# Start-up of the first batch: constant rows, split of the first projection tile, plan order and placement of the max units

A Trainium2 kernel in raw Bass, reviewed for correctness before it was run.

## The reference

~~~python
import numpy as np
import jax
import jax.numpy as jnp
def _softmax(x, axis=-1):
    return jax.nn.softmax(x, axis=axis)
def _gelu(x):
    return jax.nn.gelu(x, approximate=True)
def _silu(x):
    return jax.nn.silu(x)
def _sigmoid(x):
    return jax.nn.sigmoid(x)
def _layernorm(x, axis=-1, eps=1e-05):
    m = jnp.mean(x, axis=axis, keepdims=True)
    v = jnp.var(x, axis=axis, keepdims=True)
    return (x - m) / jnp.sqrt(v + eps)
def _scatter_add(tgt, idx, src, axis=0):
    return tgt.at[idx].add(src)
def _segment_sum(src, seg, n):
    return jax.ops.segment_sum(src, seg, n)
kernel_name = 'mk_sandwich_d1_jaxref_r4_0dc602'
def setup_inputs(seed: int=0):
    np.random.seed(seed)
    _w = jnp.asarray
    def _L0_attn_setup():
        import jax, jax.numpy as jnp
        import numpy as np
        D_MODEL = 256
        NUM_HEADS = 16
        D_K = D_MODEL // NUM_HEADS
        B, S = (4, 512)
        key = jax.random.key(seed)
        k1, k2, k3 = jax.random.split(key, 3)
        x = jax.random.normal(k1, (B, S, D_MODEL), dtype=jnp.float32)
        w_qkv = jax.random.normal(k2, (3, NUM_HEADS, D_K, D_MODEL), dtype=jnp.float32) / np.sqrt(D_MODEL)
        w_o = jax.random.normal(k3, (D_MODEL, D_MODEL), dtype=jnp.float32) / np.sqrt(D_MODEL)
        return {'x': x, 'w_qkv': w_qkv, 'w_o': w_o}
    _L0_attn_in = _L0_attn_setup()
    def _L0_ffn_setup():
        import jax, jax.numpy as jnp
        import numpy as np
        D_MODEL, D_FF, RANK = (256, 1024, 64)
        B, S = (4, 1024)
        key = jax.random.key(seed)
        ks = jax.random.split(key, 7)
        return {'x': jax.random.normal(ks[0], (B, S, D_MODEL), dtype=jnp.float32), 'U1': jax.random.normal(ks[1], (D_MODEL, RANK), dtype=jnp.float32) * 0.02, 'V1': jax.random.normal(ks[2], (RANK, D_FF), dtype=jnp.float32) * 0.02, 'b1': jnp.zeros((D_FF,), dtype=jnp.float32), 'U2': jax.random.normal(ks[3], (D_FF, RANK), dtype=jnp.float32) * 0.02, 'V2': jax.random.normal(ks[4], (RANK, D_MODEL), dtype=jnp.float32) * 0.02, 'b2': jnp.zeros((D_MODEL,), dtype=jnp.float32)}
    _L0_ffn_in = _L0_ffn_setup()
    _d = {'L0_attn_x': _L0_attn_in['x'], 'L0_attn_w_qkv': _L0_attn_in['w_qkv'], 'L0_attn_w_o': _L0_attn_in['w_o'], 'L0_ffn_U1': _L0_ffn_in['U1'], 'L0_ffn_V1': _L0_ffn_in['V1'], 'L0_ffn_b1': _L0_ffn_in['b1'], 'L0_ffn_U2': _L0_ffn_in['U2'], 'L0_ffn_V2': _L0_ffn_in['V2'], 'L0_ffn_b2': _L0_ffn_in['b2']}
    _x0 = _d['L0_attn_x']
    _d['L0_attn_x'] = jax.random.normal(jax.random.fold_in(jax.random.key(seed), 1), (8, 1024, 256), dtype=_x0.dtype)
    del _x0
    return _d
def reference(L0_attn_x, L0_attn_w_qkv, L0_attn_w_o, L0_ffn_U1, L0_ffn_V1, L0_ffn_b1, L0_ffn_U2, L0_ffn_V2, L0_ffn_b2):
    def _L0_attn_ref(x, w_qkv, w_o):
        import jax, jax.numpy as jnp
        import numpy as np
        D_MODEL = 256
        NUM_HEADS = 16
        D_K = D_MODEL // NUM_HEADS
        B, S = (4, 512)
        seq_len = x.shape[-2]
        d_k = w_qkv.shape[-2]
        qkv = jnp.einsum('bsm,qhkm->qbhsk', x, w_qkv)
        Q, K, V = (qkv[0], qkv[1], qkv[2])
        scores = jnp.einsum('bhsk,bhtk->bhst', Q, K) / jnp.sqrt(jnp.asarray(d_k, x.dtype))
        causal = jnp.tril(jnp.ones((seq_len, seq_len), dtype=bool))
        scores = jnp.where(causal, scores, -jnp.inf)
        probs = jax.nn.softmax(scores, axis=-1)
        attn = jnp.einsum('bhst,bhtk->bhsk', probs, V)
        b, h, s, k = attn.shape
        attn_cat = jnp.transpose(attn, (0, 2, 1, 3)).reshape(b, s, h * k)
        return jnp.einsum('bsd,md->bsm', attn_cat, w_o)
    def _L0_ffn_ref(x, U1, V1, b1, U2, V2, b2):
        import jax, jax.numpy as jnp
        import numpy as np
        D_MODEL, D_FF, RANK = (256, 1024, 64)
        B, S = (4, 1024)
        P = jnp.einsum('bsd,dr->bsr', x, U1)
        H = jax.nn.gelu(jnp.einsum('bsr,rf->bsf', P, V1) + b1)
        Q = jnp.einsum('bsf,fr->bsr', H, U2)
        return jnp.einsum('bsr,rd->bsd', Q, V2) + b2
    x = L0_attn_x
    x = x + _layernorm(_L0_attn_ref(_layernorm(x, axis=-1), L0_attn_w_qkv, L0_attn_w_o), axis=-1)
    x = x + _layernorm(_L0_ffn_ref(_layernorm(x, axis=-1), L0_ffn_U1, L0_ffn_V1, L0_ffn_b1, L0_ffn_U2, L0_ffn_V2, L0_ffn_b2), axis=-1)
    return x
_drawn_inputs = setup_inputs
def setup_inputs(seed=0):
    import zlib
    import numpy as np
    out = dict(_drawn_inputs(seed))
    spreads = {'L0_ffn_b1': (0.0, 0.1), 'L0_ffn_b2': (0.0, 0.1)}
    factors = {'L0_ffn_U1': 3.59, 'L0_ffn_V1': 3.605}
    for name, (base, spread) in spreads.items():
        noise = np.random.default_rng([zlib.crc32(name.encode()), seed]).standard_normal(out[name].shape)
        drawn = base * np.exp(spread * noise) if base else spread * noise
        out[name] = jnp.asarray(drawn.astype(out[name].dtype))
    for name, factor in factors.items():
        out[name] = (out[name] * factor).astype(out[name].dtype)
    return out
~~~

## The kernel before

This version passed the check below.

Parts that the change does not touch are left out, as marked.

~~~python
from contextlib import ExitStack
import concourse.bass as bass
from concourse import mybir
F32 = mybir.dt.float32
BF16 = mybir.dt.bfloat16
ALU = mybir.AluOpType
ACT = mybir.ActivationFunctionType
P = 128
DK = 16
QUAD = 4
CH = 512
EPS = 1e-5
NEG = -3.0e38
Q_STACK = (0, 1, 2, 0, 1, 0)
K_STACK = (0, 0, 0, 1, 1, 2)
STACK = len(Q_STACK) * DK
RING = 3
LAG = 2
MAX_RING = 2
ST_RING = 3
M_STEP = 9
EARLY = 8
PIECES = {"qk": 2, "v": 2, "wo": 2, "low": 2, "back": 4, "xT": 2, "attT": 2, "x2T": 2, "o": 2}
JOBS = ("xT", "qk", "v", "m", "o", "attT", "wo", "x2T", "low", "hid", "back", "res")
NUMBERED = ("load_in", "spill", "stack", "stats", "root", "norm", "add")
def build(nc, x, w_qkv_t, w_o_t, u1, v1, b1_t, u2, v2, b2, ident_in, out):
    B, S, D = x.shape
    H = D // DK
    RANK = u1.shape[1]
    FF = v1.shape[1]
    NT = S // P
    NC = S // CH
    TC = CH // P
    KD = D // P
    NF = FF // P
    NQ = H // QUAD
    VW = DK + 1
    STEPS = [(c, kt) for c in range(NC) for kt in [*range(TC * c, TC * (c + 1)), *range(TC * c)]]
    NS = len(STEPS)
    TOTAL = NQ * NS
# ... lines 41 to 44 left out
    def diagonal(k):
        c, kt = STEPS[k]
        return kt >= TC * c
    def keys(i, kc):
        return min((i + 1) * P - kc * CH, CH)
    def first_step(k):
        return k == 0 or STEPS[k - 1][0] != STEPS[k][0]
    def last_step(k):
        return k == NS - 1 or STEPS[k + 1][0] != STEPS[k][0]
    def units(r, g):
        return [("max", r, g, i, j, kc) for i in range(NT) for j in range(QUAD) for kc in range(i // TC + 1)]
    NU = len(units(0, 0))
    def columns(item):
        if item[0] in ("scores", "pv"):
            n = width(item[2] % NS)[1]
            return n if item[0] == "scores" else 2 * n
        kind = item[2] if item[0] == "piece" else item[0]
        return {"xT": 2, "x2T": 2, "attT": 2, "o": 2, "qk": 8, "v": 8, "wo": 8, "m": 1, "low": 8, "hid": 4,
                "back": 8 + 8, "res": 4}.get(kind, 0) * CH // PIECES.get(kind, 1)
    def tiles(kind, n, r, c):
        t = [(kind, n, r, tt) for tt in range(TC * c, TC * (c + 1))]
        return t[:TC // 2], t[TC // 2:]
    def way_in(put, r, t):
        for c in range(NC):
            put(t, 0, ("load_in", c, r))
            for slot, kind in ((1, "stats"), (3, "norm")):
                for half in range(2):
                    put(t + slot + c, half, *tiles(kind, 0, r, c)[half])
            put(t + 2 + c, 1, ("root", 0, r, c))
        for slot, half, c, kt in ((7, 1, 0, 0), (8, 0, 0, 1), (8, 1, 1, 0), (9, 0, 1, 1)):
            put(t + slot, half, ("xT", r, c, kt))
        for slot, half, *job in ((10, 0, 0, 0, 0), (11, 0, 0, 0, 1), (20, 0, 0, 1, 0), (20, 0, 0, 1, 1),
                                 (22, 0, 1, 0, 0), (26, 0, 1, 0, 1), (32, 0, 1, 1, 0), (32, 0, 1, 1, 1)):
            put(t + slot, half, ("qk", r, *job))
        for w, slot in enumerate((38, 40, 41, 43)):
            put(t + slot, 0, ("v", r, w))
# ... lines 81 to 117 left out
    def last_way_out(put, r, t):
        put(t - 7, 0, ("load_res", r))
        for c, at in ((0, t - 5), (1, t + 3)):
# ... lines 121 to 123 left out
            put(at + 1, 1, ("wo", r, 2 * c + 1))
            layernorm(put, 1, r, c, at + 2)
            layernorm(put, 2, r, c, at + 6)
            low_rank(put, r, c, [at + 8 + n for n in (1, 2, 2, 2, 2, 2, 2, 2, 2, 2, 3)])
            layernorm(put, 3, r, c, at + 12)
            put(at + 16, 1, ("store", r, c))
    def make_plan(first, count, last):
        slots = {}
        def put(slot, half, *items):
            slots.setdefault(slot, ([], []))[half].extend(items)
        start = 10 if first else 0
        if first:
            for c in range(NC):
                put(0, 0, ("load_in", c, 0))
                put(0, 0, *sum(tiles("stats", 0, 0, c), []), ("root", 0, 0, c))
            for c in range(NC):
                put(1, 0, *sum(tiles("norm", 0, 0, c), []))
            put(1, 1, ("constants",))
            put(2, 0, *[("xT", 0, c, kt) for c in range(NC) for kt in range(KD)])
            put(3, 0, *[("qk", 0, 0, which, c) for which in range(2) for c in range(NC)])
            put(4, 0, ("spill", 0, 0), ("spill", 1, 0), ("stack", 0, 0), ("stack", 1, 0))
            put(4, 1, *[("qk", 0, 1, which, c) for which in range(2) for c in range(NC)])
            put(4, 1, ("spill", 2, 0), ("spill", 3, 0), ("stack", 2, 0))
            put(5, 0, ("v", 0, 0), ("v", 0, 1))
            put(6, 0, *units(0, 0), ("m", 0, 0), ("rows", 0, 0))
            put(7, 0, ("v", 0, 2), ("v", 0, 3))
        for r in range(count):
            t = start + TOTAL * r
            put(t + 1, 1, ("stack", NQ - 1, r))
            if not first or r:
                way_out(put, r - 1, t)
            if not last or r < count - 1:
                way_in(put, r + 1, t)
            for g in range(NQ):
                put(t + NS * g + 6, 0, ("o", r, g, 0))
                put(t + NS * (g + 1) + 2, 1 if g == 0 else 0, ("o", r, g, 1))
                nr, ng = (r, g + 1) if g < NQ - 1 else (r + 1, 0)
                if nr < count or not last:
                    put(t + NS * g + M_STEP, 0, ("m", nr, ng), ("rows", nr, ng))
        end = start + TOTAL * count
        if last:
            last_way_out(put, count - 1, end)
        plan = []
        for t in range(max([*slots, end + LAG]) + 1):
            r, s = divmod(t - start, TOTAL)
# ... lines 169 to 181 left out
            else:
                here += pv + acc + middle + ending
            plan.append(here)
        plan = [piece for here in plan for item in here
                for piece in [("piece", n, *item) for n in range(PIECES.get(item[0], 1) - 1)] + [item]]
        ends = [n for n, item in enumerate(plan) if item[0] == "m"]
        begin = 0
        if first:
            begin = ends.pop(0) + 1
        mixed = plan[:begin]
        early = 0 if first else EARLY
        for end in ends + ([] if last else [len(plan)]):
            if end < len(plan):
                todo = units(*plan[end][1:])[early:]
            else:
                todo = units(count, 1)[:EARLY]
            early = 0
            share = sum(keys(u[3], u[5]) for u in todo) / max(sum(columns(i) for i in plan[begin:end]), 1)
            passed = placed = 0
            for item in plan[begin:end]:
                mixed.append(item)
                passed += columns(item)
                while todo and placed + keys(todo[0][3], todo[0][5]) / 2 < passed * share:
                    placed += keys(todo[0][3], todo[0][5])
                    mixed.append(todo.pop(0))
            mixed += todo
            begin = end
        return mixed + plan[begin:]
    ctx = ExitStack()
    def sb(name, shape, dt=F32):
        return ctx.enter_context(nc.sbuf_tensor(name, shape, dt))
    sems = []
    def sem(name):
        s = ctx.enter_context(nc.semaphore(name))
        sems.append(s)
        return s
    with ctx:
        wqkv = sb("wqkv", [P, KD, 3 * D])
# ... lines 220 to 244 left out
        x2T = sb("x2T", [P, KD, CH])
        hid = sb("hid", [P, NF, CH])
        backT = sb("backT", [2 * RANK, CH])
        lowT = backT[0:RANK, :]
        attT = hid[:, :, :].rearrange("p f n -> p (f n)")[:, 0:KD * S].rearrange("p (k n) -> p k n", k=KD)
        bst = sb("bst", [P, 4, NT, 6])
        mv = sb("mv", [P, 4, NT, 2])
        rstd = sb("rstd", [P, 4, NT])
        ps_max = ctx.enter_context(nc.psum_tensor("ps_max", [P, MAX_RING, CH], F32))
        ps_st = ctx.enter_context(nc.psum_tensor("ps_st", [P, ST_RING, CH], F32))
        ps_pv = ctx.enter_context(nc.psum_tensor("ps_pv", [P, CH], F32))
        ps_side = ctx.enter_context(nc.psum_tensor("ps_side", [P, 2, CH], F32))
        ident_loaded = sem("ident_loaded")
        w_loaded = sem("w_loaded")
        rest_loaded = sem("rest_loaded")
        mask_zero = sem("mask_zero")
        mask_set = sem("mask_set")
        k_ones = sem("k_ones")
        q_zeros = sem("q_zeros")
        in_loaded = [sem(f"in_loaded{c}") for c in range(NC)]
        res_loaded = sem("res_loaded")
        max_full = sem("max_full")
        max_read = sem("max_read")
        st_full = sem("st_full")
        exp_done = sem("exp_done")
        masked = sem("masked")
        pv_done = sem("pv_done")
        acc_read = sem("acc_read")
        side_full = sem("side_full")
        side_free = [sem(f"side_free{n}") for n in range(2)]
        gelu_done = sem("gelu_done")
        high_done = sem("high_done")
        split_done = sem("split_done")
        spilled = [sem(f"spilled{n}") for n in range(4)]
        stats_done = [sem(f"stats_done{n}") for n in range(4)]
# ... lines 280 to 289 left out
        scratch = nc.dram_tensor("parts_scratch", [2, 2, P, 3, S], BF16, kind="Internal").ap()
        STACK_DMAS = 2 * len(Q_STACK)
        ROWS_DMAS = 2
        def block(base, odd, first, count, last):
            plan = make_plan(first, count, last)
            order, seen = {}, {}
            for item in plan:
                stream = item[:2] if item[0] in NUMBERED + ("piece",) else "job" if item[0] in JOBS else item[0]
                order[item] = seen.get(stream, 0)
                seen[stream] = order[item] + 1
            of_kind = {}
            kinds = {}
            for item in plan:
                of_kind[item] = kinds.get(item[0], 0)
                kinds[item[0]] = of_kind[item] + 1
            splits = {job: n for n, job in enumerate(i for i in plan if i[0] in ("qk", "m"))}
            def await_item(eng, semaphore, item, per=1):
                if item in order:
                    eng.wait_ge(semaphore, per * (order[item] + 1))
            def after(eng, *job):
                if job in order:
                    n = order[job]
                    eng.wait_ge(side_free[n % 2], n // 2 + 1)
            def bank(n):
                return ps_side[:, n % 2, :]
            def batch(tensor, r):
                return tensor[base + r] if isinstance(base, int) else tensor[bass.ds(base + r, 1)][0]
            def voff(r):
                return (odd + r) % 2
            def pe_program(pe):
                def scores_for_max(r, g, i, j, kc):
                    u = order["max", r, g, i, j, kc]
                    if (i, j, kc) == (0, 0, 0):
                        await_item(pe, stacked[g], ("stack", g, r), 16 * STACK_DMAS)
                    if u >= MAX_RING:
                        pe.wait_ge(max_read, u - MAX_RING + 1)
                    n = keys(i, kc)
                    nc.tensor.matmul(ps_max[:, u % MAX_RING, 0:n], qst[0:STACK, g, j, i * P:(i + 1) * P],
                                     kst[0:STACK, g, j, kc * CH:kc * CH + n], start=True, stop=True).then_inc(max_full, 1)
                def scores(r, s, j):
                    g, k = divmod(s, NS)
                    c, kt = STEPS[k]
                    q0, n = width(k)
                    u = order["scores", r, s, j]
                    if first and u == 0:
                        pe.wait_ge(k_ones, 1)
                        pe.wait_ge(q_zeros, 1)
                    if k == 0 and j == 0:
                        await_item(pe, rows_set, ("rows", r, g), 16 * ROWS_DMAS)
                    if u >= ST_RING:
                        pe.wait_ge(exp_done, u - ST_RING + 1)
                    nc.tensor.matmul(ps_st[:, u % ST_RING, 0:n], kst[:, g, j, kt * P:(kt + 1) * P],
                                     qst[:, g, j, q0:q0 + n], start=True, stop=True).then_inc(st_full, 1)
                def times_v(r, s):
                    g, k = divmod(s, NS)
                    c, kt = STEPS[k]
                    q0, n = width(k)
                    slot = order["pv", r, s]
                    pe.wait_ge(exp_done, QUAD * (slot + 1))
                    if diagonal(k):
                        await_item(pe, masked, ("mask", r, s))
                    if first_step(k) and order["acc", r, g, c]:
                        pe.wait_ge(acc_read, order["acc", r, g, c])
                    if g == 0:
                        after(pe, "v", r, kt // 2)
                    for j in range(QUAD):
                        h = QUAD * g + j
                        mm = nc.tensor.matmul(ps_pv[32 * j:32 * j + 32, q0 - c * CH:q0 - c * CH + n],
                                              vaug[:, voff(r), kt, h * VW:h * VW + 32], prob[:, slot % RING, j, 0:n],
                                              start=first_step(k), stop=last_step(k))
                    mm.then_inc(pv_done, 1)
                def job(piece, what, r, *a):
                    n = order[(what, r, *a)]
                    begun = piece == 0
                    if n >= 2 and begun:
                        pe.wait_ge(side_free[n % 2], n // 2)
                    ps = bank(n)
                    if what in ("xT", "attT", "x2T"):
# ... lines 368 to 371 left out
                        elif what == "xT":
                            if first and of_kind[("xT", r, c, kt)] == 0:
                                pe.wait_ge(ident_loaded, 16)
                            await_item(pe, norm_done[0], ("norm", 0, r, TC * (c + 1) - 1))
                        elif what == "x2T":
                            await_item(pe, norm_done[2], ("norm", 2, r, TC * (c + 1) - 1))
                        else:
                            after(pe, "o", r, NQ - 1, c)
# ... lines 380 to 382 left out
                    elif what == "qk":
                        tile, which, c = a
                        if first and begun and of_kind[("qk", r, *a)] == 0:
                            pe.wait_ge(w_loaded, 16)
                        for kt in range(KD) if begun else ():
                            after(pe, "xT", r, c, kt)
# ... lines 389 to 402 left out
                    elif what == "m":
                        await_item(pe, max_read, units(r, *a)[-1])
                        mm = nc.tensor.transpose(ps[0:QUAD * NT, 0:P], rmax[:, :], ident[:, :])
                    elif what == "o":
                        g, c = a
                        if begun:
                            await_item(pe, acc_read, ("acc", r, g, c))
                        for t in (2 * piece, 2 * piece + 1):
                            mm = nc.tensor.transpose(ps[:, t * P:(t + 1) * P],
# ... lines 412 to 423 left out
                    elif what == "back":
# ... lines 425 to 427 left out
                        if begun:
                            await_item(pe, gelu_done, ("gelu", r, c))
                        for f in (2 * piece, 2 * piece + 1):
                            h = RANK * (f % 2)
# ... lines 432 to 453 left out
            def act_program(act):
                def exponentials(r, s, j):
                    _, n = width(s % NS)
                    slot, u = order["pv", r, s], order["scores", r, s, j]
                    if slot >= RING and j == 0:
                        act.wait_ge(pv_done, slot - RING + 1)
                    act.wait_ge(st_full, u + 1)
                    nc.scalar.activation(prob[:, slot % RING, j, 0:n], ps_st[:, u % ST_RING, 0:n], ACT.Exp,
                                         scale=float(DK) ** -0.5).then_inc(exp_done, 1)
                def outputs(r, g, c):
                    s = NS * g + [k for k in range(NS) if STEPS[k][0] == c][-1]
                    await_item(act, pv_done, ("pv", r, s))
                    former = order["acc", r, g, c] - 1
                    if former >= 0:
                        await_item(act, side_full, ("o", *[i for i in plan if i[0] == "acc"][former][1:]))
                    nc.scalar.activation(oacc[:, :], ps_pv[:, :], ACT.Copy).then_inc(acc_read, 1)
                def job(what, r, *a):
# ... lines 471 to 474 left out
                    if what in ("xT", "attT", "x2T"):
                        c, kt = a
                        dst, c0 = {"xT": (xnT, c * CH), "attT": (attT, c * CH), "x2T": (x2T, 0)}[what]
                        nc.scalar.activation(dst[:, kt, c0:c0 + CH], bank(n), ACT.Copy).then_inc(side_free[n % 2], 1)
                    elif what == "qk":
                        tile, which, c = a
                        await_item(act, spilled[which if tile else 2 + which],
                                   ("spill", which, r) if tile else ("spill", 2 + which, r - 1), 16)
                        nc.scalar.activation(parts[:, which, 0, c * CH:(c + 1) * CH], bank(n),
                                             ACT.Copy).then_inc(high_done, 1)
                    elif what == "v":
                        w, = a
                        nc.scalar.activation(
                            vaug[:, voff(r), 2 * w:2 * w + 2, 0:H * VW]
                            .rearrange("p t (h e) -> p t h e", e=VW)[:, :, :, 0:DK],
                            bank(n).rearrange("p (t h e) -> p t h e", t=2, e=DK), ACT.Copy).then_inc(side_free[n % 2], 1)
                    elif what == "wo":
                        w, = a
# ... lines 493 to 528 left out
            def dve_program(dve):
                steps = 0
                def step(ins):
                    nonlocal steps
                    steps += 1
                    ins.then_inc(dve_step, 1)
                    return steps
                def maxima(r, g, i, j, kc):
                    u = order["max", r, g, i, j, kc]
                    if first and u == 0:
                        dve.wait_ge(mask_set, 1)
                    dve.wait_ge(max_full, u + 1)
                    if kc:
                        dve.wait_ge(max_read, u)
                    n = keys(i, kc)
                    m0 = (NT - 1 - i) * P + kc * CH
                    bank, row = ps_max[:, u % MAX_RING, 0:n], rmax[:, j * NT + i:j * NT + i + 1]
                    nc.vector.tensor_tensor_reduce(
                        out=bank, in0=bank, in1=mask[:, m0:m0 + n], scale=1.0, scalar=row if kc else NEG,
                        op0=ALU.add, op1=ALU.max, accum_out=row).then_inc(max_read, 1)
                def statistics(n, r, t):
                    c = t // TC
                    if n == 0:
                        await_item(dve, in_loaded[c], ("load_in", c, r), 16)
                        src = xin
                    elif n == 1:
                        after(dve, "wo", r, t // 2)
                        src = y
                    elif n == 2:
                        await_item(dve, added[1], ("add", 1, r, t))
                        src = xres
                    else:
                        after(dve, "res", r, c, t % TC // 2)
                        src = y
                    at = step(nc.vector.bn_stats(bst[:, n, t, :], src[:, t, :]))
                    if t % TC == TC - 1:
                        dve.wait_ge(dve_step, at)
                        for tt in range(t - TC + 1, t + 1):
                            ins = nc.vector.bn_aggr(mv[:, n, tt, :], bst[:, n, tt, :])
                            if tt < t:
                                step(ins)
                        ins.then_inc(stats_done[n], 1)
                def normalise(n, r, t):
                    await_item(dve, root_done[n], ("root", n, r, t // TC))
                    src = {0: xin, 1: y, 2: xres, 3: y}[n]
                    dst = xin if n == 0 else y
                    nc.vector.tensor_scalar(dst[:, t, :], src[:, t, :], mv[:, n, t, 0:1],
                                            rstd[:, n, t:t + 1], ALU.subtract, ALU.mult).then_inc(norm_done[n], 1)
                def constants():
                    at = step(nc.vector.memset(kst[STACK:P, :, :, :].rearrange("p a b c -> p (a b c)").bitcast(F32), 0.0))
                    nc.vector.memset(vaug[:, :, :, H * VW:], 0.0)
                    nc.vector.memset(vaug[:, :, :, 0:H * VW].rearrange("p u t (h e) -> p (u t) h e", e=VW)[:, :, :, DK], 1.0)
                    dve.wait_ge(dve_step, at)
                    nc.vector.memset(kst[STACK:STACK + 2, :, :, :], 1.0).then_inc(k_ones, 1)
                def job(what, r, *a):
                    n = order[(what, r, *a)]
                    if what == "qk":
                        tile, which, c = a
                        dve.wait_ge(high_done, splits[("qk", r, *a)] + 1)
                        m = of_kind[("qk", r, *a)]
                        if m >= 2:
                            dve.wait_ge(split_done, m - 1)
                        nc.vector.tensor_tensor(rest[:, m % 2, :], bank(n), parts[:, which, 0, c * CH:(c + 1) * CH],
                                                ALU.subtract).then_inc(side_free[n % 2], 1)
                    elif what == "m":
                        dve.wait_ge(high_done, splits[("m", r, *a)] + 1)
                        nc.vector.scalar_tensor_tensor(
                            out=mrow[:, 1, :], in0=bank(n)[0:QUAD * NT, 0:P], scalar=-1.0,
                            in1=mrow[:, 0, :], op0=ALU.mult, op1=ALU.subtract).then_inc(side_free[n % 2], 1)
                    elif what == "o":
                        g, c = a
                        dve.wait_ge(side_full, n + 1)
                        parted = bank(n).rearrange("p (t j e) -> p t j e", t=TC, e=32)
                        at = step(nc.vector.reciprocal(rden[:, c, :, :], parted[:, :, :, DK]))
                        if g == 0:
                            for kt in range(KD):
                                await_item(dve, side_full, ("attT", r - 1, c, kt))
                        dve.wait_ge(dve_step, at)
                        nc.vector.tensor_tensor(
                            att[:, TC * c:TC * (c + 1), g * QUAD * DK:(g + 1) * QUAD * DK]
                            .rearrange("p t (j e) -> p t j e", e=DK),
                            parted[:, :, :, 0:DK], rden[:, c, :, :].unsqueeze(3).to_broadcast([P, TC, QUAD, DK]),
                            ALU.mult).then_inc(side_free[n % 2], 1)
                    elif what == "res":
                        c, w = a
                        dve.wait_ge(side_full, n + 1)
                        t0 = TC * c + 2 * w
                        nc.vector.tensor_tensor(y[:, t0:t0 + 2, :], bank(n).rearrange("p (t d) -> p t d", t=2),
                                                b2s[:, :].unsqueeze(1).to_broadcast([P, 2, D]),
                                                ALU.add).then_inc(side_free[n % 2], 1)
                for item in plan:
                    if item[0] == "max":
                        maxima(*item[1:])
                    elif item[0] == "stats":
                        statistics(*item[1:])
                    elif item[0] == "norm":
                        normalise(*item[1:])
                    elif item[0] == "constants":
                        constants()
                    elif item[0] in JOBS:
                        job(*item)
            def pool_program(pool):
                steps = 0
                def step(ins):
                    nonlocal steps
                    steps += 1
                    ins.then_inc(pool_step, 1)
                    return steps
                def mask_diagonal(r, s):
                    slot = order["pv", r, s]
                    pool.wait_ge(exp_done, QUAD * (slot + 1))
                    tile = prob[:, slot % RING, :, 0:P]
                    nc.gpsimd.affine_select(out=tile, in_=tile, compare_op=ALU.is_ge, fill=0.0, base=0,
                                            pattern=[[0, QUAD], [1, P]], channel_multiplier=-1).then_inc(masked, 1)
                def inverse_root(n, r, c):
                    pool.wait_ge(stats_done[n], order["root", n, r, c] + 1)
                    sl = slice(TC * c, TC * (c + 1))
                    k = step(nc.gpsimd.tensor_scalar(rstd[:, n, sl], mv[:, n, sl, 1], EPS, None, ALU.add))
                    pool.wait_ge(pool_step, k)
                    nc.gpsimd.tensor_tensor(out=rstd[:, n, sl], in0=rstd[:, n, sl], in1=mhalf[:, :],
                                            op=ALU.pow).then_inc(root_done[n], 1)
                def add_residual(n, r, t):
                    if n == 1:
                        await_item(pool, res_loaded, ("load_res", r), 16)
                    dst = xres if n == 1 else y
                    await_item(pool, norm_done[n], ("norm", n, r, t))
                    nc.gpsimd.tensor_tensor(out=dst[:, t, :], in0=y[:, t, :], in1=xres[:, t, :],
                                            op=ALU.add).then_inc(added[n], 1)
                def split(r, tile, which, c):
                    after(pool, "qk", r, tile, which, c)
                    src = rest[:, of_kind["qk", r, tile, which, c] % 2, :]
                    sl = slice(c * CH, (c + 1) * CH)
                    k = step(nc.gpsimd.tensor_copy(parts[:, which, 1, sl], src))
                    pool.wait_ge(pool_step, k)
                    nc.gpsimd.tensor_tensor(out=parts[:, which, 2, sl], in0=src, in1=parts[:, which, 1, sl],
                                            op=ALU.subtract).then_inc(split_done, 1)
                if first:
                    k = step(nc.gpsimd.memset(mhalf[:, :], -0.5))
                    nc.gpsimd.memset(mask[:, :], 0.0).then_inc(mask_zero, 1)
                    pool.wait_ge(mask_zero, 1)
                    tri = mask[:, S - P:S]
                    nc.gpsimd.affine_select(out=tri, in_=tri, compare_op=ALU.is_ge, fill=NEG, base=0,
                                            pattern=[[-1, P]], channel_multiplier=1).then_inc(mask_set, 1)
                    pool.wait_ge(pool_step, k)
                for item in plan:
                    if item[0] == "mask":
                        mask_diagonal(*item[1:])
                    elif item[0] == "root":
                        inverse_root(*item[1:])
                    elif item[0] == "add":
                        add_residual(*item[1:])
                    elif item[0] == "qk":
                        split(*item[1:])
                    elif item[0] == "constants":
                        pool.wait_ge(root_done[0], NC)
                        nc.gpsimd.memset(qst[STACK:P, :, :, :].rearrange("p a b c -> p (a b c)").bitcast(F32),
                                         0.0).then_inc(q_zeros, 1)
                        pool.wait_ge(q_zeros, 1)
            def sp_program(sp):
                def spill(n, r):
                    tile, which = divmod(n, 2)
                    for c in range(NC):
                        after(sp, "qk", r, tile, which, c)
                    sp.wait_ge(split_done, of_kind["qk", r, tile, which, NC - 1] + 1)
                    for g in (2 * tile, 2 * tile + 1):
                        await_item(sp, stacked[g], ("stack", g, r - 1), 16 * STACK_DMAS)
                    sp.dma_start(scratch[tile, which], parts[:, which, :, :]).then_inc(spilled[n], 16)
                def stack(g, r):
                    tile, h0 = g // 2, QUAD * (g % 2)
                    await_item(sp, st_full, ("scores", r - 1, NS * (g + 1) - 1, QUAD - 1))
                    for dst, which, held in ((qst, 0, Q_STACK), (kst, 1, K_STACK)):
                        await_item(sp, spilled[2 * tile + which], ("spill", 2 * tile + which, r), 16)
                        rows = scratch[tile, which, h0 * DK:(h0 + QUAD) * DK].rearrange("(j p) a n -> a p j n", p=DK)
                        for n, part in enumerate(held):
                            sp.dma_start(dst[n * DK:(n + 1) * DK, g, :, :], rows[part]).then_inc(stacked[g], 16)
                def max_rows(r, g):
                    if first and order["rows", r, g] == 0:
                        sp.wait_ge(q_zeros, 1)
                    after(sp, "m", r, g)
                    for part in range(2):
                        row = qst[STACK + part:STACK + part + 1, g, :, :]
                        sp.dma_start(row.rearrange("a j (i q) -> a (j i) q", q=P), mrow[:, part, :]).then_inc(rows_set, 16)
                for item in plan:
                    if item[0] == "load_in":
                        _, c, r = item
                        for kt in range(KD):
                            after(sp, "xT", r - 1, c, kt)
                        sl = slice(TC * c, TC * (c + 1))
                        sp.dma_start(xin[:, sl, :], batch(x_b, r)[:, sl, :]).then_inc(in_loaded[c], 16)
                        if first and r == 0 and c == NC - 1:
                            weights(sp)
                    elif item[0] == "load_res":
                        _, r = item
                        await_item(sp, added[3], ("add", 3, r - 1, NT - 1))
                        sp.dma_start(xres[:, :, :], batch(x_b, r)).then_inc(res_loaded, 16)
                    elif item[0] == "spill":
                        spill(*item[1:])
# ... lines 726 to 729 left out
                    elif item[0] == "store":
                        _, r, c = item
                        await_item(sp, added[3], ("add", 3, r, TC * (c + 1) - 1))
                        sl = slice(TC * c, TC * (c + 1))
                        sp.dma_start(batch(out_b, r)[:, sl, :], y[:, sl, :]).then_inc(stored, 16)
                for c in range(NC):
                    if ("load_in", c) in seen:
                        sp.wait_ge(in_loaded[c], 16 * seen["load_in", c])
                if "load_res" in seen:
                    sp.wait_ge(res_loaded, 16 * seen["load_res"])
                for n in range(4):
                    if ("spill", n) in seen:
                        sp.wait_ge(spilled[n], 16 * seen["spill", n])
                for g in range(NQ):
                    if ("stack", g) in seen:
                        sp.wait_ge(stacked[g], 16 * STACK_DMAS * seen["stack", g])
                sp.wait_ge(rows_set, 16 * ROWS_DMAS * seen["rows"])
                if "store" in seen:
                    sp.wait_ge(stored, 16 * seen["store"])
                if first:
                    sp.wait_ge(rest_loaded, 16 * REST)
            for s in sems:
                nc.sync.sem_clear(s)
# ... lines 753 to 759 left out
        REST = 8
        def weights(sp):
            sp.dma_start(ident[:, :], ident_in).then_inc(ident_loaded, 16)
            sp.dma_start(wqkv[:, :, :], w_qkv_t.rearrange("(k p) m -> p k m", p=P)).then_inc(w_loaded, 16)
            for dst, src in ((wo, w_o_t.rearrange("(k p) m -> p k m", p=P)), (u1s, u1.rearrange("(k p) r -> p k r", p=P)),
                             (v1s, v1), (b1s, b1_t), (u2s, u2.rearrange("(f p) r -> p f r", p=P)),
                             (v2s[0:RANK, :], v2), (v2s[RANK:2 * RANK, :], v2), (b2s, b2.partition_broadcast(P))):
                sp.dma_start(dst[:], src).then_inc(rest_loaded, 16)
        block(0, 0, True, 1, False)
        with nc.Fori(0, (B - 2) // 2) as pair:
            block(2 * pair + 1, 1, False, 2, False)
        block(B - 1, (B - 1) % 2, False, 1, True)
def kernel(L0_attn_x, L0_attn_w_qkv, L0_attn_w_o, L0_ffn_U1, L0_ffn_V1, L0_ffn_b1, L0_ffn_U2, L0_ffn_V2, L0_ffn_b2):
# ... lines 773 to 790 left out
    args = [nc.dram_tensor(n + "_dram", list(a.shape), mybir.dt.from_np(a.dtype), kind="ExternalInput").ap()
            for n, a in arrays.items()]
    out = nc.dram_tensor("out_dram", list(x.shape), F32, kind="ExternalOutput").ap()
# ... lines 794 to 796 left out
~~~

## The change

The change shortens the start of the first batch and evens out VectorE's load. The score matmul contracts over only the 98 rows that carry data, so the zero fills of `kst` and `qst` go away. GpSimd writes the two rows of ones as packed bf16 pairs. VectorE splits the first projection tile itself, the second tile's projection and spill move later in the plan, and max units are spread by how much VectorE time each item leaves free.

~~~diff
--- before.py
+++ after.py
@@ -1,5 +1,6 @@
 from contextlib import ExitStack
+import numpy as np
 import concourse.bass as bass
 from concourse import mybir
 F32 = mybir.dt.float32
 BF16 = mybir.dt.bfloat16
@@ -10,8 +11,9 @@
 QUAD = 4
 CH = 512
 EPS = 1e-5
 NEG = -3.0e38
+TWO_ONES = float(np.array([0x3F803F80], np.uint32).view(np.float32)[0])
 Q_STACK = (0, 1, 2, 0, 1, 0)
 K_STACK = (0, 0, 0, 1, 1, 2)
 STACK = len(Q_STACK) * DK
 RING = 3
@@ -60,8 +62,12 @@
             return n if item[0] == "scores" else 2 * n
         kind = item[2] if item[0] == "piece" else item[0]
         return {"xT": 2, "x2T": 2, "attT": 2, "o": 2, "qk": 8, "v": 8, "wo": 8, "m": 1, "low": 8, "hid": 4,
                 "back": 8 + 8, "res": 4}.get(kind, 0) * CH // PIECES.get(kind, 1)
+    def vector_free(item):
+        kind = item[0]
+        busy = {"stats": 1.6, "norm": 1.5, "qk": 3, "o": 3, "res": 3, "m": 1}.get(kind, 0)
+        return columns(item) - busy * CH
     def tiles(kind, n, r, c):
         t = [(kind, n, r, tt) for tt in range(TC * c, TC * (c + 1))]
         return t[:TC // 2], t[TC // 2:]
     def way_in(put, r, t):
@@ -137,17 +143,17 @@
                 put(0, 0, ("load_in", c, 0))
                 put(0, 0, *sum(tiles("stats", 0, 0, c), []), ("root", 0, 0, c))
             for c in range(NC):
                 put(1, 0, *sum(tiles("norm", 0, 0, c), []))
-            put(1, 1, ("constants",))
+            put(1, 1, ("ones",))
             put(2, 0, *[("xT", 0, c, kt) for c in range(NC) for kt in range(KD)])
             put(3, 0, *[("qk", 0, 0, which, c) for which in range(2) for c in range(NC)])
             put(4, 0, ("spill", 0, 0), ("spill", 1, 0), ("stack", 0, 0), ("stack", 1, 0))
-            put(4, 1, *[("qk", 0, 1, which, c) for which in range(2) for c in range(NC)])
-            put(4, 1, ("spill", 2, 0), ("spill", 3, 0), ("stack", 2, 0))
             put(5, 0, ("v", 0, 0), ("v", 0, 1))
+            put(5, 1, *[("qk", 0, 1, which, c) for which in range(2) for c in range(NC)])
             put(6, 0, *units(0, 0), ("m", 0, 0), ("rows", 0, 0))
             put(7, 0, ("v", 0, 2), ("v", 0, 3))
+            put(7, 1, ("spill", 2, 0), ("spill", 3, 0), ("stack", 2, 0))
         for r in range(count):
             t = start + TOTAL * r
             put(t + 1, 1, ("stack", NQ - 1, r))
             if not first or r:
@@ -195,13 +201,13 @@
                 todo = units(*plan[end][1:])[early:]
             else:
                 todo = units(count, 1)[:EARLY]
             early = 0
-            share = sum(keys(u[3], u[5]) for u in todo) / max(sum(columns(i) for i in plan[begin:end]), 1)
+            share = sum(keys(u[3], u[5]) for u in todo) / max(sum(vector_free(i) for i in plan[begin:end]), 1)
             passed = placed = 0
             for item in plan[begin:end]:
                 mixed.append(item)
-                passed += columns(item)
+                passed += vector_free(item)
                 while todo and placed + keys(todo[0][3], todo[0][5]) / 2 < passed * share:
                     placed += keys(todo[0][3], todo[0][5])
                     mixed.append(todo.pop(0))
             mixed += todo
@@ -258,10 +264,9 @@
         w_loaded = sem("w_loaded")
         rest_loaded = sem("rest_loaded")
         mask_zero = sem("mask_zero")
         mask_set = sem("mask_set")
-        k_ones = sem("k_ones")
-        q_zeros = sem("q_zeros")
+        ones_set = sem("ones_set")
         in_loaded = [sem(f"in_loaded{c}") for c in range(NC)]
         res_loaded = sem("res_loaded")
         max_full = sem("max_full")
         max_read = sem("max_read")
@@ -311,8 +316,10 @@
                     n = order[job]
                     eng.wait_ge(side_free[n % 2], n // 2 + 1)
             def bank(n):
                 return ps_side[:, n % 2, :]
+            def by_vector(r, tile):
+                return first and r == 0 and tile == 0
             def batch(tensor, r):
                 return tensor[base + r] if isinstance(base, int) else tensor[bass.ds(base + r, 1)][0]
             def voff(r):
                 return (odd + r) % 2
@@ -331,16 +338,15 @@
                     c, kt = STEPS[k]
                     q0, n = width(k)
                     u = order["scores", r, s, j]
                     if first and u == 0:
-                        pe.wait_ge(k_ones, 1)
-                        pe.wait_ge(q_zeros, 1)
+                        pe.wait_ge(ones_set, 2)
                     if k == 0 and j == 0:
                         await_item(pe, rows_set, ("rows", r, g), 16 * ROWS_DMAS)
                     if u >= ST_RING:
                         pe.wait_ge(exp_done, u - ST_RING + 1)
-                    nc.tensor.matmul(ps_st[:, u % ST_RING, 0:n], kst[:, g, j, kt * P:(kt + 1) * P],
-                                     qst[:, g, j, q0:q0 + n], start=True, stop=True).then_inc(st_full, 1)
+                    nc.tensor.matmul(ps_st[:, u % ST_RING, 0:n], kst[0:STACK + 2, g, j, kt * P:(kt + 1) * P],
+                                     qst[0:STACK + 2, g, j, q0:q0 + n], start=True, stop=True).then_inc(st_full, 1)
                 def times_v(r, s):
                     g, k = divmod(s, NS)
                     c, kt = STEPS[k]
                     q0, n = width(k)
@@ -573,14 +579,12 @@
                     src = {0: xin, 1: y, 2: xres, 3: y}[n]
                     dst = xin if n == 0 else y
                     nc.vector.tensor_scalar(dst[:, t, :], src[:, t, :], mv[:, n, t, 0:1],
                                             rstd[:, n, t:t + 1], ALU.subtract, ALU.mult).then_inc(norm_done[n], 1)
-                def constants():
-                    at = step(nc.vector.memset(kst[STACK:P, :, :, :].rearrange("p a b c -> p (a b c)").bitcast(F32), 0.0))
+                def ones():
                     nc.vector.memset(vaug[:, :, :, H * VW:], 0.0)
-                    nc.vector.memset(vaug[:, :, :, 0:H * VW].rearrange("p u t (h e) -> p (u t) h e", e=VW)[:, :, :, DK], 1.0)
-                    dve.wait_ge(dve_step, at)
-                    nc.vector.memset(kst[STACK:STACK + 2, :, :, :], 1.0).then_inc(k_ones, 1)
+                    nc.vector.memset(vaug[:, :, :, 0:H * VW].rearrange("p u t (h e) -> p (u t) h e", e=VW)[:, :, :, DK],
+                                     1.0).then_inc(ones_set, 1)
                 def job(what, r, *a):
                     n = order[(what, r, *a)]
                     if what == "qk":
                         tile, which, c = a
@@ -589,8 +593,15 @@
                         if m >= 2:
                             dve.wait_ge(split_done, m - 1)
                         nc.vector.tensor_tensor(rest[:, m % 2, :], bank(n), parts[:, which, 0, c * CH:(c + 1) * CH],
                                                 ALU.subtract).then_inc(side_free[n % 2], 1)
+                        if by_vector(r, tile):
+                            src, sl = rest[:, m % 2, :], slice(c * CH, (c + 1) * CH)
+                            after(dve, "qk", r, *a)
+                            at = step(nc.vector.tensor_copy(parts[:, which, 1, sl], src))
+                            dve.wait_ge(dve_step, at)
+                            nc.vector.tensor_tensor(parts[:, which, 2, sl], src, parts[:, which, 1, sl],
+                                                    ALU.subtract).then_inc(split_done, 1)
                     elif what == "m":
                         dve.wait_ge(high_done, splits[("m", r, *a)] + 1)
                         nc.vector.scalar_tensor_tensor(
                             out=mrow[:, 1, :], in0=bank(n)[0:QUAD * NT, 0:P], scalar=-1.0,
@@ -622,10 +633,10 @@
                     elif item[0] == "stats":
                         statistics(*item[1:])
                     elif item[0] == "norm":
                         normalise(*item[1:])
-                    elif item[0] == "constants":
-                        constants()
+                    elif item[0] == "ones":
+                        ones()
                     elif item[0] in JOBS:
                         job(*item)
             def pool_program(pool):
                 steps = 0
@@ -654,8 +665,10 @@
                     await_item(pool, norm_done[n], ("norm", n, r, t))
                     nc.gpsimd.tensor_tensor(out=dst[:, t, :], in0=y[:, t, :], in1=xres[:, t, :],
                                             op=ALU.add).then_inc(added[n], 1)
                 def split(r, tile, which, c):
+                    if by_vector(r, tile):
+                        return
                     after(pool, "qk", r, tile, which, c)
                     src = rest[:, of_kind["qk", r, tile, which, c] % 2, :]
                     sl = slice(c * CH, (c + 1) * CH)
                     k = step(nc.gpsimd.tensor_copy(parts[:, which, 1, sl], src))
@@ -678,13 +691,13 @@
                     elif item[0] == "add":
                         add_residual(*item[1:])
                     elif item[0] == "qk":
                         split(*item[1:])
-                    elif item[0] == "constants":
+                    elif item[0] == "ones":
                         pool.wait_ge(root_done[0], NC)
-                        nc.gpsimd.memset(qst[STACK:P, :, :, :].rearrange("p a b c -> p (a b c)").bitcast(F32),
-                                         0.0).then_inc(q_zeros, 1)
-                        pool.wait_ge(q_zeros, 1)
+                        nc.gpsimd.memset(kst[STACK:STACK + 2, :, :, :].rearrange("p a b c -> p (a b c)").bitcast(F32),
+                                         TWO_ONES).then_inc(ones_set, 1)
+                        pool.wait_ge(ones_set, 2)
             def sp_program(sp):
                 def spill(n, r):
                     tile, which = divmod(n, 2)
                     for c in range(NC):
@@ -701,10 +714,8 @@
                         rows = scratch[tile, which, h0 * DK:(h0 + QUAD) * DK].rearrange("(j p) a n -> a p j n", p=DK)
                         for n, part in enumerate(held):
                             sp.dma_start(dst[n * DK:(n + 1) * DK, g, :, :], rows[part]).then_inc(stacked[g], 16)
                 def max_rows(r, g):
-                    if first and order["rows", r, g] == 0:
-                        sp.wait_ge(q_zeros, 1)
                     after(sp, "m", r, g)
                     for part in range(2):
                         row = qst[STACK + part:STACK + part + 1, g, :, :]
                         sp.dma_start(row.rearrange("a j (i q) -> a (j i) q", q=P), mrow[:, part, :]).then_inc(rows_set, 16)
~~~

## The check

The check is the build for the chip, then a run in the instruction-level simulator with its race detector on. The run must end, and the outputs must be finite and agree with the reference within bounds. The ways it can end:

A. it passes
B. a data race: two accesses to the same memory (SBUF, PSUM or DRAM) that nothing orders, a PSUM bank conflict among them
C. a semaphore race: a wait that different increments can meet, or an increment or clear that is not ordered with a wait and can change what the wait sees
D. deadlock or hang: instructions wait on each other for ever, whether the build finds the cycle, the simulator stops, or the run times out
E. NaN or inf turns up in an output or on the way
F. wrong values: finite, but they differ from the reference by more than the check allows
G. a read of memory that was never written or still holds another tile's data, or an access out of bounds
H. the build refuses the kernel: no space, an operand or instruction that the hardware rules do not allow, or a check of the builder such as low-precision accumulation
I. the chip stops the program with an error

## The review, before the run

Sizes: S=1024, NT=8, NC=2, NQ=4, STACK=96, NS=12, TOTAL=48.

**`split_done`, now incremented by two engines.** This place deserves the least trust.
- In the first block, `of_kind` numbers tile 0 as m=0..3 (VectorE) and tile 1 as m=4..7 (GpSimd).
- GpSimd's m=4 increment follows `after(pool, "qk", ...)`, which is met by VectorE's m=4 subtract. That subtract is behind m=3's last `tensor_tensor` on the in-order VectorE queue. The kernel already relies on this completion order: only the last `bn_aggr` raises `stats_done`, yet GpSimd reads all four tiles.
- The increments are therefore totally ordered. `spill(0,0)` waits for 2, `spill(1,0)` for 4, `spill(2,0)` for 6 and `spill(3,0)` for 8, and each value has one meaning.
- `dve.wait_ge(split_done, m - 1)` for m=4 and m=5 needs 3 and 4, which are m=2 and m=3, the previous users of `rest[:, m % 2]`.

**VectorE split.** The copy reads `rest` after `after(dve, "qk", r, *a)`, the completion of its own subtract. The final subtract reads the middle part after `dve_step`. Neither wait depends on a later item. `split` returns early under the same `by_vector` test, so nothing is counted twice.

**`parts` reused by tile 1.** ACT waits on `spilled[which]` before overwriting the high part. VectorE then waits on `high_done`, and GpSimd waits on VectorE. Tile 0's spill has therefore read all three parts first.

**`ones_set`.** VectorE and GpSimd each add one, unordered, and both waits are for 2, the total. No single increment can satisfy either. GpSimd's own wait cannot hang, because VectorE's `ones()` depends only on earlier norms, whose roots GpSimd issues beforehand. The second `vaug` memset carries the increment and the first precedes it on the same queue. PE waits before its first `scores`, hence before any `times_v`.

**98-row matmul.** Rows 0..95 come from the stack DMAs. `kst[96:98]` comes from a memset over all groups. `qst[96:98, g]` comes from two `max_rows` DMAs of 32×128=4096 elements, all of `QUAD*S`. PE waits on `rows_set`. No instruction reads rows 98..127 any more, so leaving them unwritten is harmless. Dropping the `q_zeros` wait in `max_rows` is right because nothing else writes those rows. Operands start at partition 0, and 98 contraction rows are fewer than the array's 128.

**Packed ones.** 0x3F803F80 is a normal fp32 value and converts exactly from a Python float. Each half is bf16 1.0. The view is 2×8192 fp32 at partition 96, four-byte aligned. The contraction is the old one without its zero terms.

**Plan order.** Tile 1 `qk` sits at slot 5, before the first `m`. Its spills and `stack` 2 sit at slot 7, after `rows(0,0)`. `units(0,1)` need `stack(1,0)` from slot 4. `units(0,2)` start after `m(0,1)` at slot 19. `stack(3,0)` is at slot 11. ACT's waits on `spill(2)` and `spill(3)` come with batch 1's `qk`, from slot 20 on. Every visible dependency points backwards in the plan.

**Unit placement.** `vector_free` can be negative, so `passed` may fall, but placed units are never withdrawn and `mixed += todo` flushes the rest before `m`. The old weighting put a full group's first unit at `m` itself or at the first item with columns. The new one gives `m` zero (512−512), so the first unit cannot come earlier relative to its `stack`. The eight early units total 1536 keys over at most roughly 11,000 free columns. They start after the first score. `rmax` is safe because units follow the transpose on PE and VectorE waits on `max_full`. `ps_max` keeps its ring wait.

**Other checks.** `k_ones`, `q_zeros` and `constants` are replaced in all visible code. VectorE's two SBUF inputs both start at partition 0, so the cross-quadrant hazard in the Trainium skill's "VectorE: DVE Perf Modes" does not arise. No PSUM bank gains a new reader. The remaining risk is the hidden plan lines and a builder rule on 98 rows.

Chances: A 87%, B 3%, C 3%, D 2%, E 0.5%, F 1.5%, G 1%, H 1.5%, I 0.5%.

Forecast: A

## The result

The version passed the check.

## Why

The version passed, so the points below say what keeps each risky place right. No earlier failing try of this change is shown, and each slip named here is not run.

**`split_done` from two engines.** The first block numbers tile 0 as m=0..3 on VectorE and tile 1 as m=4..7 on GpSimd.
- GpSimd starts m=4 after `after(pool, "qk", r, tile, which, c)`. VectorE's m=4 subtract raises that semaphore, and it sits behind m=3's last `tensor_tensor` in VectorE's queue, so the values stay in order.
- `sp.wait_ge(split_done, of_kind["qk", r, tile, which, NC - 1] + 1)` asks for 2, 4, 6 and 8. `dve.wait_ge(split_done, m - 1)` asks for 3 and 4 at m=4 and m=5, which are the last uses of the two `rest` halves.
- Without the early `return` under `by_vector(r, tile)` in `split`, both engines would split tile 0 and count it twice. A spill's wait could then be met too soon, and both engines would write `parts`.

**Inside VectorE's split.** `after(dve, "qk", r, *a)` orders the copy after the subtract that fills `rest`. `dve.wait_ge(dve_step, at)` orders the last subtract after the copy. Without either, a read would follow a write on the same engine with no wait.

**`ones_set`.** VectorE's second `vaug` memset and GpSimd's `kst` memset each add one. Both waits, `pe.wait_ge(ones_set, 2)` and `pool.wait_ge(ones_set, 2)`, ask for the sum, so the order of the two does not matter. A wait for 1 by GpSimd could have been met by either.

**98 rows.** Both operands of the score matmul became `[0:STACK + 2]`, whose last row is 97. Rows 0..95 come from the stack DMAs. `kst` rows 96 and 97 come from the memset, and `qst` rows 96 and 97 from two `max_rows` DMAs that PE awaits on `rows_set`. Had both operands kept 128 rows, the matmul would have read rows 98..127, which nothing shown writes any more, and the simulator fills such memory with NaN.

In the code shown, only the old zero fill and the row DMA wrote `qst` rows 96 and 97. With the fill gone, the `q_zeros` wait in `max_rows` had nothing left to order.

**Packed ones.** `TWO_ONES` is 0x3F803F80, so each half of a word is bf16 1.0. With fp32 1.0 (0x3F800000) in its place, every other key column would hold 0 and miss the subtraction of the row maximum.

**Moved items.** Tile 1's `qk` stays after `spill(0,0)` and `spill(1,0)`, which ACT awaits before it overwrites `parts`. `spill(2,0)`, `spill(3,0)` and `stack(2,0)` now follow `rows(0,0)`. Group 2's units come only after `m(0,1)`, at slot 10 + 9 = 19, well past slot 7.

**Placement of units.** `vector_free` changes only where units stand between their two `m` items. All engines read the same plan. `mixed += todo` places what is left before the next `m`, whose transpose waits on `max_read` for the group's last unit, so `rmax` is complete when it is transposed.

The pass does not settle whether the start became faster. It does not show the exact mixed order either, since `width` and part of the plan are left out.

## On a chip

The Trainium skill's "VectorE: DVE Perf Modes" says the flush between VectorE operations is not a data-visibility fence, and the new path waits on `side_free` and then on `dve_step` between its dependent steps. The code also lets the second `vaug` memset's increment stand for the first, and m=4's subtract stand for m=3's last operation. Nothing shown runs either on a chip, nor compares the bf16 rounding of VectorE's copy with GpSimd's.

## The review in hindsight

The review was right. The deciding step was numbering the first block's splits as m=0..3 and m=4..7. With that it showed that GpSimd's first increment cannot precede VectorE's last, and matched the first batch's `spill` waits, and the `rest` waits at m=4 and m=5, to one value each. It also accounted for every row of the 98 by its writer, which closed the uninitialised read that removing the zero fills invites.

One passage is weaker than it looks. The "roughly 11,000 free columns" for the early units cannot be worked out from the printed lines, because `width` is left out. The remark that a full group's first unit cannot come earlier survives the larger `share`, since `passed` stays at or below zero until an item with columns has gone by. The figure did not decide the forecast: the units stay between the same two `m` items, and the visible stacks they need lie earlier in the plan.

## What to carry to other kernels

When a change removes a fill, shrink every read to the rows that still have a writer, and name that writer row by row for both operands. When a second engine starts to raise a counting semaphore, number the increments and show that those of the two engines are ordered, or that every wait asks for the sum of all. When work moves to another engine, check that the old engine skips it under the same condition.
